# A change to a kernel

A Trainium2 kernel in raw Bass. Each change is traced through the code before it is run; then its result is given, and at the end why.

## The inputs

The reference program's inputs, by name, type and shape:

~~~text
x: float32 [2, 512, 512]
ctx_1024: float32 [2, 8192, 512]
mask_Bx1x1xS2_if1: int32 [2, 1, 1, 8192]
L0_xattn_Wq: float32 [512, 512]
L0_xattn_bq: float32 [512]
L0_xattn_Wk: float32 [512, 512]
L0_xattn_bk: float32 [512]
L0_xattn_Wv: float32 [512, 512]
L0_xattn_bv: float32 [512]
L0_xattn_Wo: float32 [512, 512]
L0_xattn_bo: float32 [512]
L0_attn_W_qkv: float32 [1536, 512]
L0_attn_b_qkv: float32 [1536]
L0_attn_W_lat: float32 [32, 32]
L0_attn_b_lat: float32 [32]
L0_attn_W_proj: float32 [512, 512]
L0_attn_b_proj: float32 [512]
L0_ffn_gate_w: float32 [16, 512]
L0_ffn_up_w: float32 [16, 2048, 512]
L0_ffn_up_b: float32 [16, 2048]
L0_ffn_gw: float32 [16, 2048, 512]
L0_ffn_gb: float32 [16, 2048]
L0_ffn_down_w: float32 [16, 512, 2048]
L0_ffn_down_b: float32 [16, 512]
L0_ffn_sh_gate_w: float32 [1024, 512]
L0_ffn_sh_up_w: float32 [1024, 512]
L0_ffn_sh_down_w: float32 [512, 1024]
~~~

## The kernel

This version passes the check below. Parts that the changes do not touch are left out, as marked.

~~~python
from collections import deque
from contextlib import ExitStack
import numpy as np
import concourse.bass as bass
from concourse import mybir
F32 = mybir.dt.float32
F32R = mybir.dt.float32r
I32 = mybir.dt.int32
U32 = mybir.dt.uint32
ALU = mybir.AluOpType
ACT = mybir.ActivationFunctionType
AX = mybir.AxisListType
P = 128
B, SQ, D = 2, 512, 512
T = B * SQ
TT = T // P
H, DH = 16, 32
G = D // P
J = P // DH
DC = D // P
SK = 8192
CK = 512
NCH = SK // CK
KT = CK // P
BG = B * G
# ... lines 26 to 30 left out
E, FF, CAP = 16, 2048, 128
SH = 1024
class Chain:
    def __init__(self, engine, sem):
        self.engine, self.sem, self.count = engine, sem, 0
# ... lines 36 to 41 left out
def program(nc, x, ctx_t, mask, wq, bq, wk, bk, wv, bv, ident_d, blocks_d, wo, bo, wqkv, bqkv, wlat, blat_c,
            blat_r, wmask_d, wproj, bproj, gate_w, up_w, gw, down_w, bias_d, pick_d, sh_gate, sh_up, sh_down, out):
    st = ExitStack()
    with st:
        def sem(name):
            return st.enter_context(nc.semaphore(name))
# ... lines 48 to 52 left out
        kh_d = dram("kh_d", [G, B * NCH, P, CK], F32)
        kl_d = dram("kl_d", [G, B * NCH, P, CK], F32)
        v_d = dram("v_d", [G, B * NCH, P, KT, P], F32)
        mask_d = dram("mask_d", [B * NCH, CK], F32)
        PS = st.enter_context(nc.psum_tensor("PS", [P, 8, 512], F32))
        X = st.enter_context(nc.sbuf_tensor("X", [P, TT, D], F32))
        ident = st.enter_context(nc.sbuf_tensor("ident", [P, P], F32))
# ... lines 60 to 64 left out
        s_var, s_root = sem("variance_ready"), sem("root_ready")
        def emit_root(act, tmp, k):
            act.wait_ge(s_var, k)
            nc.scalar.activation(tmp[:, :, 9], tmp[:, :, 8], ACT.Sqrt).then_inc(s_root, 1)
# ... lines 69 to 74 stand in the diff
                n = chain.mark(v.bn_aggr(tmp[:, i, 6:8], tmp[:, i, 0:6]))
            chain.engine.wait_ge(chain.sem, n)
            v.tensor_scalar(tmp[:, :, 8], tmp[:, :, 7], EPS, None, ALU.add).then_inc(s_var, 1)
            chain.engine.wait_ge(s_root, k)
            chain.link(v.reciprocal(tmp[:, :, 10], tmp[:, :, 9]))
            chain.link(v.tensor_tensor(tmp[:, :, 11], tmp[:, :, 8], tmp[:, :, 10], ALU.mult))
# ... lines 81 to 86 left out
        AT = st.enter_context(nc.sbuf_tensor("AT", [P, BG, SQ], F32))
        WO = st.enter_context(nc.sbuf_tensor("WO", [P, G, D], F32))
        attn = ExitStack()
        KS = [attn.enter_context(nc.sbuf_tensor("KS0", [P, J, CK], F32R))]
        QS = [attn.enter_context(nc.sbuf_tensor("QS0", [P, J, SQ], F32R))]
# ... lines 92 to 109 left out
                         mask_d[chunk].partition_broadcast(J).unsqueeze(0)).then_inc(s_kv[s], 16)
        def load_values(sp, s, N):
# ... lines 112 to 119 stand in the diff
        s_whi, s_wlo, s_qst = sem("w_hi_ready"), sem("w_lo_ready"), [sem(f"q_stored{i}") for i in range(2)]
        s_rows, s_rowst, s_dch = sem("rows_ready"), sem("rows_stored"), sem("dve_chain1")
        s_cx = [sem(f"ctx_in{i}") for i in range(2)]
        s_chi, s_clo = sem("ctx_hi_ready"), sem("ctx_lo_ready")
        s_kps, s_vps, s_kh, s_kl, s_vs = (sem(n) for n in (
            "k_psum_ready", "v_psum_ready", "k_hi_ready", "k_lo_ready", "v_ready"))
        s_kvst = [sem(f"kv_stored{i}") for i in range(2)]
        s_b, s_bp, s_bo = sem("bound_step"), sem("bound_product"), sem("output_bias_in")
        with ExitStack() as s1, nc.Block() as block:
            def sb(name, shape, dt=F32):
                return s1.enter_context(nc.sbuf_tensor(name, shape, dt))
            WKH, WKL, WVH, WVL = (sb(n, [P, DC, D], F32R) for n in ("WKH", "WKL", "WVH", "WVL"))
# ... lines 132 to 137 left out
            CH = [sb(f"CH{i}", [P, DC, CK], F32R) for i in range(2)]
            CL = [sb(f"CL{i}", [P, DC, CK], F32R) for i in range(2)]
            KH = [sb(f"KH{i}", [P, G, CK], F32R) for i in range(2)]
            KL = [sb(f"KL{i}", [P, G, CK], F32R) for i in range(2)]
            VS = [sb(f"VS{i}", [P, KT, D]) for i in range(2)]
            kx = sb("kx", [P, 4, BG])
            WK, WV = KL[1], VS[1]
            WQ, BO = WO, QQ[:, 0, :]
            CX = [AT[:, 0:DC], AT[:, DC:2 * DC]]
# ... lines 147 to 150 left out
            def _(sp):
                def load_ctx(n, s):
                    sp.wait_ge(s_clo, n + 1)
                    sp.dma_start(CX[s], ctx_t[n]).then_inc(s_cx[s], 16)
                def stores(n, s):
                    sp.wait_ge(s_kh, n * G + G)
                    sp.dma_start(kh_d[:, bass.ds(n, 1)].rearrange("g n p k -> p (g n) k"), KH[s][:].bitcast(F32)).then_inc(s_kvst[s], 16)
                    sp.wait_ge(s_kl, n * G + 2 * G)
                    sp.dma_start(kl_d[:, bass.ds(n, 1)].rearrange("g n p k -> p (g n) k"), KL[s][:].bitcast(F32)).then_inc(s_kvst[s], 16)
# ... lines 160 to 168 stand in the diff
                sp.dma_start(bk_s[:], bk).then_inc(s_small, 16)
                sp.dma_start(bv_s[:], bv.partition_broadcast(P)).then_inc(s_small, 16)
                sp.dma_start(WQ[:], wq).then_inc(s_wq, 16)
                sp.dma_start(WV[:], wv).then_inc(s_wv, 16)
                sp.dma_start(MI[:], mask).then_inc(s_mask, 16)
                sp.dma_start(CX[1], ctx_t[1]).then_inc(s_cx[1], 16)
# ... lines 175 to 200 left out
                sp.wait_ge(s_kvst[0], STORES + 1)
                load_queries(sp, 0, 0)
# ... lines 203 to 209 stand in the diff
                chain = Chain(dve, s_dch)
                def split(n, s):
                    dve.wait_ge(s_chi, n + 1)
                    v.tensor_tensor(CL[s][:], CX[s], CH[s][:].bitcast(F32), ALU.subtract).then_inc(s_clo, 1)
# ... lines 214 to 224 left out
                def largest(n):
                    dve.wait_ge(s_nrm, n + 1)
                    v.tensor_reduce(qn2[:, n:n + 1], PS[:, n % 2, :], AX.X, ALU.max).then_inc(s_nmax, 1)
                dve.sem_inc(s_clo, 2)
                dve.sem_inc(s_kl, G)
                dve.sem_inc(s_vs, KT)
# ... lines 231 to 240 stand in the diff
                key_max(0, 0)
                dve.wait_ge(s_whi, 2)
                v.tensor_tensor(WVL[:], WV[:], WVH[:].bitcast(F32), ALU.subtract).then_inc(s_wlo, 1)
                dve.wait_ge(s_mask, 16)
                v.tensor_scalar(MR, MI[:], 0, MASKED, ALU.is_equal, ALU.mult).then_inc(s_rows, 1)
                split(1, 1)
# ... lines 247 to 288 left out
                bound.link(v.tensor_reduce(kx[:, 3, 0:1], kx[:, 2, :], AX.X, ALU.max))
                values(n, s, 2)
                dve.wait_ge(s_bp, 2)
                bound.link(v.tensor_reduce(kx[0:1, 3, 1:2], PS[0:1, 1, 0:P], AX.X, ALU.max))
                bound.link(v.tensor_scalar(flag[:], kx[0:1, 3, 1:2], (BOUND / SCALE) ** 2, None, ALU.is_le))
                values(n, s, 3)
# ... lines 295 to 310 stand in the diff
                    key_high(0, 0, g)
                act.wait_ge(s_wlo, 1)
                for i in range(TT):
# ... lines 314 to 321 left out
                for n in range(BG):
# ... lines 323 to 327 left out
                    nc.scalar.activation(QH[:, n % 2, :], PS[:, 6 + n % 2, :], ACT.Identity,
                                         bias=bq_s[:, g:g + 1]).then_inc(s_qh, 1)
# ... lines 330 to 344 left out
            def _(pe):
                def keys(n, s):
                    pe.wait_ge(s_clo, n + 3)
                    for g in range(G):
                        pe.wait_ge(s_kl, n * G + g + 1)
                        terms = [(w, a, c) for c in range(DC) for w, a in ((WKH, CH), (WKH, CL), (WKL, CH))]
                        for k, (w, a, c) in enumerate(terms):
                            mm = pe.matmul(PS[:, g, :], w[:, c, g * P:(g + 1) * P], a[s][:, c, :],
                                           start=(k == 0), stop=(k == len(terms) - 1))
                        mm.then_inc(s_kps, 1)
                def values(n, s, t):
                    pe.wait_ge(s_vs, n * KT + t + 1)
                    terms = [(a, w, c) for c in range(DC) for a, w in ((CH, WVH), (CH, WVL), (CL, WVH))]
                    for k, (a, w, c) in enumerate(terms):
                        mm = pe.matmul(PS[:, G + t, :], a[s][:, c, t * P:(t + 1) * P], w[:, c, :],
                                       start=(k == 0), stop=(k == len(terms) - 1))
                    mm.then_inc(s_vps, 1)
                def norms(n):
                    pe.wait_ge(s_sq, n + 1)
                    if n >= 2:
# ... lines 365 to 372 stand in the diff
                    if i >= 2:
                        pe.wait_ge(s_xt, i - 1)
                    for c in range(DC):
                        m = pe.transpose(PS[:, 4 + i % 2, c * P:(c + 1) * P], XN[:, i, c * P:(c + 1) * P], ident[:])
                    m.then_inc(s_tp, 1)
                pe.wait_ge(s_wq, 16)
# ... lines 379 to 420 left out
        with ExitStack() as s4, nc.Block() as block:
# ... lines 422 to 457 left out
            def _(pe):
                with pe.If(pe.value_load(flag[0:1, 0:1]) == 0):
                    pe.sem_inc(s_mps, 1)
                    with pe.Fori(0, B) as b:
                        with pe.Fori(0, G) as g:
                            with pe.Fori(0, NCH // 2) as i:
                                for s in range(2):
                                    N = (b * G + g) * NCH + i * 2 + s
                                    pe.wait_ge(s_mq, (b * G + g) * (16 * J) + 16 * J)
                                    pe.wait_ge(s_mk[s], ((b * G + g) * (NCH // 2) + i) * 32 + 32)
                                    for k in range(KK):
                                        pe.wait_ge(s_mx, N * KK + 2 * KK - 8 + k + 1)
                                        q, j = divmod(k, J)
                                        pe.matmul(PS[:, k % 8, :], QM[:, j, q * P:(q + 1) * P], KC[s][:],
                                                  start=True, stop=True).then_inc(s_mps, 1)
            @block.vector
            def _(dve):
                v = nc.vector
                with dve.If(dve.value_load(flag[0:1, 0:1]) == 0):
# ... lines 477 to 481 left out
                    with dve.Fori(0, B) as b:
                        with dve.Fori(0, G) as g:
                            dve.wait_ge(s_mrow, b * G + g + 1)
                            v.memset(RM[:], -3e38).then_inc(s_mch, 1)
                            with dve.Fori(0, NCH // 2) as i:
                                for s in range(2):
                                    N = (b * G + g) * NCH + i * 2 + s
# ... lines 489 to 502 left out
        FS = SH // P
        NT = 5
        ORDER = ([f"wo{i}" for i in range(TT)] + [f"t2{i}" for i in range(4)]
                 + ["k00", "k01", "kl00", "k02", "kl01", "k03", "kl02", "q00", "kl03"] + [f"t2{i}" for i in range(4, TT)]
                 + ["q01", "q02", "q03"]
                 + ["v00", "v01", "v02", "v03", "k10"] + [f"vl0{t}" for t in range(NT)]
                 + ["pv00", "kl10", "k11", "pv01", "kl11", "k12", "pv02", "kl12", "k13", "kl13", "q10", "pv03", "q11", "q12",
                    "pv04", "q13"]
                 + [f"pj{i}" for i in range(4)] + [f"v1{g}" for g in GEN] + [f"t3{i}" for i in range(4)]
                 + [f"vl1{t}" for t in range(NT)] + ["gate0"]
# ... lines 513 to 519 stand in the diff
            bank, nth = HB[name]
            if nth:
                pe.wait_ge(s_free[bank], nth)
            return bank
        def filled(engine, name):
            bank, nth = HB[name]
            engine.wait_ge(s_full[bank], nth + 1)
            return bank
        def evicted(engine, name):
            bank, nth = HB[name]
            engine.wait_ge(s_free[bank], nth + 1)
# ... lines 531 to 562 left out
        BANK, SUMS = bank_tables()
# ... lines 564 to 576 left out
            def _(sp):
                for s in range(2):
                    sp.wait_ge(s_kvst[s], STORES * NC_ALL // 2 + 1)
                sp.dma_start(WO[:], wo).then_inc(s_wo, 16)
                sp.wait_ge(s_row, 4)
                for N in range(1, BG * NCH):
                    bg, n = divmod(N, NCH)
                    if n == 0:
                        if bg >= 2:
                            sp.wait_ge(s_s, (bg - 1) * 2 * GT)
                        load_queries(sp, bg % 2, bg)
                    if N >= 2:
                        sp.wait_ge(s_s, (N - 1) * UN)
                    load_keys(sp, N % 2, N, bg % B * NCH + n)
                    if N >= 2:
                        sp.wait_ge(s_pv, (N - 1) * KT)
                    load_values(sp, N % 2, N)
            @block.gpsimd
            def _(pool):
                for s in range(2):
                    pool.wait_ge(s_kvst[s], STORES * NC_ALL // 2 + 1)
                nc.gpsimd.memset(KS[1][3 * DH:P].bitcast(F32), 1.0).then_inc(s_row, 1)
                nc.gpsimd.memset(QS[1][3 * DH:P].bitcast(F32), 0.0).then_inc(s_row, 1)
# ... lines 600 to 722 left out
        FC = 4
        FT = FF // FC // P
        TB = TT // B
        h_d = dram("h_d", [T, D], F32)
        RAWS, PAIRS = 6, 5
        RAW = st.enter_context(nc.sbuf_tensor("RAW", [P, RAWS, 4, 512], F32))
        pick = st.enter_context(nc.sbuf_tensor("pick", [P, 4 * E + 2], F32))
        score = st.enter_context(nc.sbuf_tensor("score", [CAP, E], F32))
        token = st.enter_context(nc.sbuf_tensor("token", [CAP, E], U32))
        s_to, s_out, s_g0 = sem("topk_out"), sem("base_stored"), sem("first_gathered")
        XG0, BR, BT = AT[:, 0, :], WO[:, 0:3, :], AT[:, 1:4, :]
        s_raw = [sem(f"raw_weights_in{i}") for i in range(RAWS)]
        s_hi, s_lo, s_used = sem("weights_hi"), sem("weights_lo"), sem("weights_used")
        s_xh, s_xl, s_br, s_bs = sem("rows_hi"), sem("rows_lo"), sem("expert_biases_in"), sem("expert_biases_split")
        STEPS = E * FC
        TILES = [("g", 0), ("u", 0)]
        for S in range(STEPS):
            TILES += ([("g", S + 1), ("u", S + 1)] if S + 1 < STEPS else []) + [("d", S)]
        NTH = {tile: n for n, tile in enumerate(TILES)}
        EARLY = 3
        def load_raw(sp, n):
            kind, S = TILES[n]
            if n >= RAWS:
                sp.wait_ge(s_lo, n - RAWS + 1)
            src = {"g": gw, "u": up_w, "d": down_w}[kind]
            sp.dma_start(RAW[:, n % RAWS], src[S // FC, S % FC]).then_inc(s_raw[n % RAWS], 16)
        def weights_hi(act, n):
            act.wait_ge(s_raw[n % RAWS], 16 * (n // RAWS + 1))
            if n >= PAIRS:
                act.wait_ge(s_used, n - PAIRS + 1)
            nc.scalar.activation(WH[n % PAIRS][:], RAW[:, n % RAWS], ACT.Copy).then_inc(s_hi, 1)
        def weights_lo(dve, n):
            dve.wait_ge(s_hi, n + 1)
            nc.vector.tensor_tensor(WL3[n % PAIRS][:], RAW[:, n % RAWS], WH[n % PAIRS][:].bitcast(F32), ALU.subtract).then_inc(s_lo, 1)
        s_wk6, s_wq6, s_wv6, s_cst, s_lat, s_wp, s_gw = (sem(n) for n in (
            "window_key_weights_in", "window_query_weights_in", "window_value_weights_in", "middle_constants_in",
            "latent_weights_in", "projection_in", "gate_weights_in"))
        s_sg, s_su, s_sd = ([sem(f"shared_{n}_in{i}") for i in range(2)] for n in ("gate", "up", "down"))
# ... lines 761 to 767 left out
        with ExitStack() as s6:
            def sb(name, shape, dt=F32):
                return s6.enter_context(nc.sbuf_tensor(name, shape, dt))
            EX = sb("EX", [P, 6, 4, 512])
            WK6, WQ6, WV6 = (sb(n, [P, DC, D]) for n in ("WK6", "WQ6", "WV6"))
            VE = sb("VE", [P, G, EXT])
            XT2 = [sb(f"XT2{b}", [P, DC, SQ]) for b in range(B)]
            HS = sb("HS", [P, FS, SQ])
            BA, BLc, WL, GW = sb("BA", [P, 3 * G]), sb("BLc", [P, 1]), sb("WL", [P, P]), sb("GW", [P, DC, E])
            NX, LW, RW = (sb(n, [TILEQ, 2, 2 * G]) for n in ("NX", "LW", "RW"))
# ... lines 778 to 780 left out
        def se(name, shape, dt=F32):
            return s7.enter_context(nc.sbuf_tensor(name, shape, dt))
        WH, WL3 = [], []
# ... lines 784 to 788 left out
        BIAS, PICK = se("BIAS", [P, 3, 512], F32R), se("PICK", [P, 4 * E], F32R)
        SPARE = se("SPARE", [P, 512 - 4 * E])
        XEH, XEL = ([se(f"{n}{i}", [P, DC, CAP], F32R) for i in range(2)] for n in ("XEH", "XEL"))
        for i in range(4, PAIRS):
            weight_pair(i)
# ... lines 794 to 799 stand in the diff
            at = B * G * EXT
            VL = [low[:, at + b * NT * D:at + (b + 1) * NT * D].rearrange("p (t d) -> p t d", t=NT) for b in range(B)]
# ... lines 802 to 820 left out
            def _(sp):
# ... lines 822 to 851 left out
                for i in range(4):
                    evicted(sp, f"dn{i}")
                    sp.dma_start(out[i * P:(i + 1) * P, :], X[:, i, :]).then_inc(s_out, 16)
                filled(sp, "gate1")
                filled(sp, "g13")
                sp.dma_start(BR, bias_d).then_inc(s_br, 16)
# ... lines 858 to 863 stand in the diff
                pool.wait_ge(s_mh, 1)
                for k in range(2 * B):
                    q = slice(k % B * TB, (k % B + 1) * TB)
                    pool.wait_ge(s_var6, k + 1)
                    nc.gpsimd.tensor_tensor(tmp[:, q, 10], tmp[:, q, 8], minus_half[:], ALU.pow).then_inc(s_root6, 1)
                pool.wait_ge(s_to, 2)
# ... lines 870 to 875 stand in the diff
                    name = f"t{k}{i}"
                    pe.wait_ge(s_tok, ((k - 2) * B + i // TB) * TB + i % TB + 1)
                    bank = claim(pe, name)
                    for c in range(DC):
                        m = pe.transpose(PS[:, bank, c * P:(c + 1) * P], XN[:, i % TB, c * P:(c + 1) * P], ident[:])
                    m.then_inc(s_full[bank], 1)
                def product(name, w, src, f):
                    bank = claim(pe, name)
                    for c in range(DC):
                        m = pe.matmul(PS[:, bank, :], w[:, c, f * P:(f + 1) * P], src[:, c, :], start=(c == 0), stop=(c == DC - 1))
                    m.then_inc(s_full[bank], 1)
# ... lines 887 to 943 left out
                def gate(b, f):
                    if b == 0 and f % 4 == 0:
                        pe.wait_ge(s_sg[f // 4], 16)
                    product(f"g{b}{f}", SG[f // 4], XT7[b], f % 4)
                def up(b, f):
                    if b == 0 and f % 4 == 0:
                        pe.wait_ge(s_su[f // 4], 16)
                    product(f"u{b}{f}", SU[f // 4], XT7[b], f % 4)
                def down(i):
                    if i == 0:
                        pe.wait_ge(s_sd[0], 16)
                    if i % TB == 0:
                        evicted(pe, f"u{i // TB}{FS - 2}")
                    bank = claim(pe, f"dn{i}")
                    for f in range(FS):
                        if i == 0 and f == FS // 2:
                            pe.wait_ge(s_sd[1], 16)
                        if i % TB == 0 and f == FS - 1:
                            evicted(pe, f"u{i // TB}{f}")
                        m = pe.matmul(PS[:, bank, :], HS[:, f, i % TB * P:(i % TB + 1) * P], SD[f // 4][:, f % 4, :],
                                      start=(f == 0), stop=(f == FS - 1))
                    m.then_inc(s_full[bank], 1)
# ... lines 966 to 979 left out
                product("k03", WK6, XT2[0], 3)
                latent_keys(0, 2)
                pe.wait_ge(s_wq6, 16)
                product("q00", WQ6, XT2[0], 0)
                latent_keys(0, 3)
                for i in range(4, TT):
# ... lines 986 to 1003 stand in the diff
                product("k10", WK6, XT2[1], 0)
# ... lines 1005 to 1089 left out
                for f in range(FS):
                    gate(1, f)
                    up(1, f)
                down(4)
                down(5)
                pe.wait_ge(s_tk, 1)
                bank = claim(pe, "topk")
# ... lines 1097 to 1108 stand in the diff
                    bank = filled(act, f"t{k}{i}")
                    nc.scalar.activation(dst[:, :, i % TB * P:(i % TB + 1) * P],
                                         PS[:, bank, :].rearrange("p (c t) -> p c t", c=DC), ACT.Copy).then_inc(s_free[bank], 1)
                def biased(name, dst, part, g):
                    bank = filled(act, name)
                    nc.scalar.activation(dst, PS[:, bank, :], ACT.Identity,
                                         bias=BA[:, part * G + g:part * G + g + 1]).then_inc(s_free[bank], 1)
# ... lines 1116 to 1127 left out
                def exps(b, k):
# ... lines 1129 to 1132 left out
                    for jj in range(2):
                        for g in range(G):
                            c = jj * G + g
                            m = nc.scalar.activation(PW[h % 2][:, jj, g, :], SM[h % 2][:, jj, g, :], ACT.Exp,
                                                     bias=NX[:, h % 2, c:c + 1], accum_out=LW[:, h % 2, c:c + 1])
# ... lines 1138 to 1144 left out
                def silu(b, f):
                    if b and f == 0:
                        filled(act, "dn3")
                    bank = filled(act, f"g{b}{f}")
                    nc.scalar.activation(HS[:, f, :], PS[:, bank, :], ACT.Silu).then_inc(s_free[bank], 1)
# ... lines 1150 to 1218 left out
                for f in range(FS):
                    silu(1, f)
                act.wait_ge(s_br, 32)
                filled(act, "u17")
                nc.scalar.activation(PICK[:], pick[:, 0:4 * E], ACT.Copy).then_inc(s_bs, 1)
                nc.scalar.activation(BIAS[:], BR, ACT.Copy).then_inc(s_bs, 1)
                for n in range(EARLY):
# ... lines 1226 to 1231 stand in the diff
                chain = Chain(dve, s_c6)
                topk = Chain(dve, s_lt)
                def residual(names, tiles):
                    last = None
                    for name, i in zip(names, tiles):
                        bank = filled(dve, name)
# ... lines 1238 to 1241 left out
                        last = (name, i)
# ... lines 1243 to 1315 left out
                def hidden(b, f):
                    evicted(dve, f"g{b}{f}")
                    bank = filled(dve, f"u{b}{f}")
                    v.tensor_tensor(HS[:, f, :], PS[:, bank, :], HS[:, f, :], ALU.mult).then_inc(s_free[bank], 1)
# ... lines 1320 to 1410 left out
                v.tensor_tensor(BT, BR, BIAS[:].bitcast(F32), ALU.subtract).then_inc(s_bs, 1)
                dve.wait_ge(s_bs, 3)
                v.tensor_scalar(BT, BT, pick[:, 4 * E + 1:4 * E + 2], None, ALU.mult).then_inc(s_bs, 1)
                dve.wait_ge(s_bs, 4)
                v.scalar_tensor_tensor(BIAS[:], BIAS[:].bitcast(F32), pick[:, 4 * E:4 * E + 1], BT, ALU.mult, ALU.add
                                       ).then_inc(s_bs, 1)
# ... lines 1417 to 1598 stand in the diff
def by_partition(b):
    return np.ascontiguousarray(b.reshape(-1, P).T)
# ... lines 1601 to 1664 left out
~~~

## The check

Each version is built for the chip and then run in the instruction-level simulator with its race detector on. The run must end, and the outputs must be finite and agree with the reference within bounds. A version can fail by a data race, a semaphore race, a deadlock, NaN or inf, wrong values, a read of memory that it has not written, or a refusal by the build. The simulator fills memory that was never written with NaN and refuses most reads of bytes that still belong to an earlier tile.

## Change 1, to the kernel above

~~~diff
--- before.py
+++ after.py
@@ -69,6 +69,8 @@
         def emit_layernorm(chain, src, dst, tmp, ready, k):
             v = nc.vector
             for i in range(TT):
+                if i % 2 == 0:
+                    chain.engine.wait_ge(s_x[i // 2], 16)
                 n = chain.mark(v.bn_stats(tmp[:, i, 0:6], src[:, i, :]))
             chain.engine.wait_ge(chain.sem, n)
             for i in range(TT):
@@ -112,8 +114,9 @@
             sp.dma_start(VC[s][:], v_d.rearrange("g n p t d -> (g n) p t d")[N]).then_inc(s_v[s], 16)
         NC_ALL = B * NCH
         STORES = 16 * (2 + G)
-        s_x, s_wq, s_wk, s_wv, s_small, s_mask = (sem(n) for n in (
-            "x_in", "wq_in", "wk_in", "wv_in", "small_in", "mask_in"))
+        s_wq, s_wv, s_small, s_mask = (sem(n) for n in ("wq_in", "wv_in", "small_in", "mask_in"))
+        s_x, s_wk, s_c0 = ([sem(f"{n}_in{i}") for i in range(DC)] for n in ("x", "wk", "first_ctx"))
+        s_fhi, s_flo = sem("first_slices_hi"), sem("first_slices_lo")
         s_xn, s_tp, s_xt = sem("xn_ready"), sem("turned_ready"), sem("xt_ready")
         s_q, s_qh, s_ql, s_sq, s_nrm, s_nmax = (sem(n) for n in (
             "q_ready", "q_hi_ready", "q_lo_ready", "q_square_ready", "q_norm_ready", "q_norm_max"))
@@ -160,9 +163,11 @@
                     sp.wait_ge(s_vs, n * KT + 2 * KT)
                     for g in range(G):
                         sp.dma_start(v_d[g, n], VS[s][:, :, g * P:(g + 1) * P]).then_inc(s_kvst[s], 16)
-                sp.dma_start(WK[:].bitcast(F32), wk).then_inc(s_wk, 16)
-                sp.dma_start(CX[0], ctx_t[0]).then_inc(s_cx[0], 16)
-                sp.dma_start(X[:], x.rearrange("(i p) d -> p i d", p=P)).then_inc(s_x, 16)
+                for c in range(DC):
+                    sp.dma_start(WK[:, c].bitcast(F32), wk[:, c]).then_inc(s_wk[c], 16)
+                    sp.dma_start(CX[0][:, c], ctx_t[0][:, c]).then_inc(s_c0[c], 16)
+                for i in range(TT // 2):
+                    sp.dma_start(X[:, 2 * i:2 * i + 2], x[2 * i * P:(2 * i + 2) * P].rearrange("(i p) d -> p i d", p=P)).then_inc(s_x[i], 16)
                 sp.dma_start(ident[:], ident_d).then_inc(s_small, 16)
                 sp.dma_start(blocks[:], blocks_d).then_inc(s_small, 16)
                 sp.dma_start(bq_s[:], bq).then_inc(s_small, 16)
@@ -203,7 +208,15 @@
                 load_keys(sp, 0, 0, 0)
                 load_values(sp, 0, 0)
                 stores(NC_ALL - 2, 0)
-                stores(NC_ALL - 1, 1)
+                n, s = NC_ALL - 1, 1
+                sp.wait_ge(s_kh, n * G + G)
+                sp.dma_start(kh_d[:, n].rearrange("g p k -> p g k"), KH[s][:].bitcast(F32)).then_inc(s_kvst[s], 16)
+                sp.wait_ge(s_kl, n * G + 2 * G)
+                sp.dma_start(kl_d[:, n].rearrange("g p k -> p g k"), KL[s][:].bitcast(F32)).then_inc(s_kvst[s], 16)
+                for t in range(KT):
+                    sp.wait_ge(s_vs, n * KT + KT + t + 1)
+                    sp.dma_start(v_d[:, n, :, t, :].rearrange("g p d -> p g d"),
+                                 VS[s][:, t, :].rearrange("p (g d) -> p g d", g=G)).then_inc(s_kvst[s], 16)
             @block.vector
             def _(dve):
                 v = nc.vector
@@ -231,10 +244,20 @@
                 v.memset(ones[:], 1.0)
                 v.memset(RZ.bitcast(F32), 0.0).then_inc(s_rows, 1)
                 v.memset(RO.bitcast(F32), 1.0).then_inc(s_rows, 1)
-                dve.wait_ge(s_whi, 1)
-                v.tensor_tensor(WKL[:], WK[:].bitcast(F32), WKH[:].bitcast(F32), ALU.subtract).then_inc(s_wlo, 1)
-                split(0, 0)
-                dve.wait_ge(s_x, 16)
+                for c in range(DC):
+                    last = c == DC - 1
+                    if last:
+                        dve.wait_ge(s_whi, 1)
+                    else:
+                        dve.wait_ge(s_fhi, 2 * c + 1)
+                    v.tensor_tensor(WKL[:, c], WK[:, c].bitcast(F32), WKH[:, c].bitcast(F32), ALU.subtract
+                                    ).then_inc(s_wlo if last else s_flo, 1)
+                    if last:
+                        dve.wait_ge(s_chi, 1)
+                    else:
+                        dve.wait_ge(s_fhi, 2 * c + 2)
+                    v.tensor_tensor(CL[0][:, c], CX[0][:, c], CH[0][:, c].bitcast(F32), ALU.subtract
+                                    ).then_inc(s_clo if last else s_flo, 1)
                 emit_layernorm(chain, X, XN, tmp, s_xn, 1)
                 dve.wait_ge(s_small, 80)
                 key_lows(0, 0)
@@ -295,16 +318,19 @@
             @block.scalar
             def _(act):
                 def split(n, s, m):
-                    act.wait_ge(s_cx[s], m * 16 + 16)
+                    act.wait_ge(s_cx[s], m * 16 + 16 * s)
                     act.wait_ge(s_vps, n * KT + KT)
                     nc.scalar.activation(CH[s][:], CX[s], ACT.Copy).then_inc(s_chi, 1)
                 def key_high(n, s, g):
                     act.wait_ge(s_kps, n * G + g + 1)
                     nc.scalar.activation(KH[s][:, g, :], PS[:, g, :], ACT.Identity,
                                          bias=bk_s[:, g:g + 1]).then_inc(s_kh, 1)
-                act.wait_ge(s_wk, 16)
-                nc.scalar.activation(WKH[:], WK[:].bitcast(F32), ACT.Copy).then_inc(s_whi, 1)
-                split(0, 0, 0)
+                for c in range(DC):
+                    last = c == DC - 1
+                    act.wait_ge(s_wk[c], 16)
+                    nc.scalar.activation(WKH[:, c], WK[:, c].bitcast(F32), ACT.Copy).then_inc(s_whi if last else s_fhi, 1)
+                    act.wait_ge(s_c0[c], 16)
+                    nc.scalar.activation(CH[0][:, c], CX[0][:, c], ACT.Copy).then_inc(s_chi if last else s_fhi, 1)
                 emit_root(act, tmp, 1)
                 act.wait_ge(s_small, 80)
                 for g in range(G):
@@ -365,8 +391,18 @@
                         pe.wait_ge(s_nmax, n - 1)
                     pe.matmul(PS[:, n % 2, :], blocks[:], QQ[:, n % 2, :], start=True, stop=True).then_inc(s_nrm, 1)
                 pe.sem_inc(s_vps, 2 * KT)
-                pe.wait_ge(s_wlo, 1)
-                keys(0, 0)
+                for c in range(DC):
+                    if c < DC - 1:
+                        pe.wait_ge(s_flo, 2 * c + 2)
+                    else:
+                        pe.wait_ge(s_wlo, 1)
+                        pe.wait_ge(s_clo, 3)
+                    for g in range(G):
+                        for k, (w, a) in enumerate(((WKH, CH), (WKH, CL), (WKL, CH))):
+                            mm = pe.matmul(PS[:, g, :], w[:, c, g * P:(g + 1) * P], a[0][:, c, :],
+                                           start=(c == 0 and k == 0), stop=(c == DC - 1 and k == 2))
+                        if c == DC - 1:
+                            mm.then_inc(s_kps, 1)
                 pe.wait_ge(s_small, 80)
                 for i in range(TT):
                     pe.wait_ge(s_xn, i + 1)
@@ -513,7 +549,7 @@
                  + ["g00", "u00", "g01", "u01", "g02", "pv10", "u02", "g03", "pv11", "u03", "g04", "pv12", "u04", "g05",
                     "pv13", "u05", "g06", "pv14", "u06"]
                  + [f"pj{i}" for i in range(4, TT)] + ["g07", "u07", "dn0", "dn1"] + [f"t3{i}" for i in range(4, TT)] + ["gate1", "dn2", "dn3"]
-                 + [f"{w}1{f}" for f in range(FS) for w in "gu"] + ["dn4", "dn5", "topk", "dn6", "dn7", "rows0"])
+                 + [f"{w}1{f}" for f in range(FS) for w in "gu"] + ["dn4", "dn5", "topk", "dn6", "rows0", "dn7"])
         HB = {name: (i % 4, i // 4) for i, name in enumerate(ORDER)}
         s_full, s_free = [sem(f"bank{k}_full") for k in range(4)], [sem(f"bank{k}_evicted") for k in range(4)]
         def claim(pe, name):
@@ -794,6 +830,179 @@
         GE, HE = ([se(f"{n}{i}", [CAP, 512]) for i in range(2)] for n in ("GE", "HE"))
         HTH, HTL = ([se(f"{n}{i}", [P, FT, CAP], F32R) for i in range(2)] for n in ("HTH", "HTL"))
         YO = [se(f"YO{i}", [CAP, D]) for i in range(2)]
+        s_g1, s_ga, s_gb = sem("second_gathered"), sem("tokens_gathered"), sem("last_tokens_gathered")
+        s_si, s_hid, s_t, s_hth, s_htl, s_xt, s_y, s_sc = (sem(n) for n in (
+            "expert_silu", "expert_hidden", "hidden_turned", "hidden_hi", "hidden_lo",
+            "expert_rows_turned", "expert_output", "expert_scattered"))
+        XG = [XG0] + [AT[:, i, :] for i in range(2, 8)] + [X[:, i, :] for i in range(TT)] + [WO[:, 3, :]]
+        def experts_sync(sp):
+            for n in range(RAWS, len(TILES)):
+                load_raw(sp, n)
+        def experts_gpsimd(pool):
+            def gather(e, landed):
+                nc.gpsimd.indirect_dma_start(XG[e], None, h_d, bass.IndirectOffsetOnAxis(ap=token[:, e:e + 1], axis=0)
+                                             ).then_inc(landed, 16)
+            pool.wait_ge(s_bs, 5)
+            gather(1, s_g1)
+            for e in range(2, 7):
+                gather(e, s_ga)
+            pool.wait_ge(s_out, 16 * TT)
+            for e in range(7, E):
+                gather(e, s_gb)
+            for e in range(E):
+                pool.wait_ge(s_y, e + 1)
+                if e:
+                    pool.wait_ge(s_sc, 16 * e)
+                nc.gpsimd.indirect_dma_start(out, bass.IndirectOffsetOnAxis(ap=token[:, e:e + 1], axis=0), YO[e % 2][:], None,
+                                             compute_op=ALU.add).then_inc(s_sc, 16)
+            pool.wait_ge(s_sc, 16 * E)
+        def experts_tensor(pe):
+            def bias(bank, column, part):
+                pe.matmul(PS[:, bank, :], PICK[:, column:column + 1].to_broadcast([P, CAP]), BIAS[:, part, :], start=True, stop=False)
+            def rows_product(kind, S, bank):
+                e, k = divmod(S, FC)
+                n = NTH[kind, S]
+                bias(bank, e * FC + k, 0 if kind == "g" else 1)
+                pe.wait_ge(s_lo, n + 1)
+                hi, lo = WH[n % PAIRS], WL3[n % PAIRS]
+                terms = [(x, w, c) for c in range(DC) for x, w in ((XEH, hi), (XEH, lo), (XEL, hi))]
+                for i, (x, w, c) in enumerate(terms):
+                    m = pe.matmul(PS[:, bank, :], x[e % 2][:, c, :], w[:, c, :], start=False, stop=i == len(terms) - 1)
+                m.then_inc(s_used, 1)
+            def gate(S):
+                if S >= 2:
+                    pe.wait_ge(s_si, S - 1)
+                if S == 0:
+                    evicted(pe, "rows0")
+                elif S % FC == 0:
+                    pe.wait_ge(s_xl, S // FC)
+                rows_product("g", S, S % 2)
+            def up(S):
+                if S >= 2:
+                    pe.wait_ge(s_hid, S - 1)
+                rows_product("u", S, 2 + S % 2)
+            def turn_hidden(S):
+                pe.wait_ge(s_hid, S + 1)
+                if S:
+                    pe.wait_ge(s_htl, S)
+                for f in range(FT):
+                    m = pe.transpose(PS[:, 4, f * P:(f + 1) * P], HE[S % 2][:, f * P:(f + 1) * P], ident[:])
+                m.then_inc(s_t, 1)
+            def down(S):
+                e, k = divmod(S, FC)
+                n = NTH["d", S]
+                bank = 5 + e % 2
+                if k == 0:
+                    if e >= 2:
+                        pe.wait_ge(s_y, e - 1)
+                    bias(bank, e * FC, 2)
+                pe.wait_ge(s_lo, n + 1)
+                pe.wait_ge(s_htl, S + 1)
+                hi, lo = WH[n % PAIRS], WL3[n % PAIRS]
+                terms = [(h, w, f) for f in range(FT) for h, w in ((HTH, hi), (HTH, lo), (HTL, hi))]
+                for i, (h, w, f) in enumerate(terms):
+                    m = pe.matmul(PS[:, bank, :], h[S % 2][:, f, :], w[:, f, :], start=False,
+                                  stop=k == FC - 1 and i == len(terms) - 1)
+                m.then_inc(s_used, 1)
+            def turn_rows(e):
+                if e == 1:
+                    pe.wait_ge(s_g1, 16)
+                elif e < 7:
+                    pe.wait_ge(s_ga, 16 * 5)
+                else:
+                    pe.wait_ge(s_gb, 16 * (E - 7))
+                if e >= 2:
+                    pe.wait_ge(s_xl, e - 1)
+                for c in range(DC):
+                    m = pe.transpose(PS[:, 7, c * P:(c + 1) * P], XG[e][:, c * P:(c + 1) * P], ident[:])
+                m.then_inc(s_xt, 1)
+            pe.wait_ge(s_bs, 5)
+            for name in ("dn5", "dn6", "dn7"):
+                evicted(pe, name)
+            gate(0)
+            up(0)
+            for S in range(STEPS):
+                if S + 1 < STEPS:
+                    gate(S + 1)
+                turn_hidden(S)
+                if S + 1 < STEPS:
+                    up(S + 1)
+                down(S)
+                if S % FC == 1 and S // FC + 1 < E:
+                    turn_rows(S // FC + 1)
+        def experts_scalar(act):
+            def silu(S):
+                act.wait_ge(s_used, NTH["g", S] + 1)
+                if S >= 2:
+                    act.wait_ge(s_hid, S - 1)
+                nc.scalar.activation(GE[S % 2][:], PS[:, S % 2, :], ACT.Silu).then_inc(s_si, 1)
+            def hidden_hi(S):
+                act.wait_ge(s_t, S + 1)
+                if S >= 2:
+                    act.wait_ge(s_used, NTH["d", S - 2] + 1)
+                nc.scalar.activation(HTH[S % 2][:], PS[:, 4, :].rearrange("p (f t) -> p f t", f=FT), ACT.Copy).then_inc(s_hth, 1)
+            def rows_hi(e):
+                act.wait_ge(s_xt, e)
+                if e >= 2:
+                    act.wait_ge(s_used, NTH["u", (e - 1) * FC - 1] + 1)
+                nc.scalar.activation(XEH[e % 2][:], PS[:, 7, :].rearrange("p (c t) -> p c t", c=DC), ACT.Copy).then_inc(s_xh, 1)
+            def split(n):
+                if EARLY <= n < len(TILES):
+                    weights_hi(act, n)
+            for n in range(EARLY, 4):
+                split(n)
+            filled(act, "dn7")
+            for n in range(4, PAIRS):
+                split(n)
+            silu(0)
+            for S in range(STEPS):
+                if S % FC == 2 and S // FC + 1 < E:
+                    rows_hi(S // FC + 1)
+                split(3 * S + PAIRS)
+                hidden_hi(S)
+                split(3 * S + PAIRS + 1)
+                if S + 1 < STEPS:
+                    silu(S + 1)
+                split(3 * S + PAIRS + 2)
+        def experts_vector(dve):
+            v = nc.vector
+            def hidden(S):
+                dve.wait_ge(s_si, S + 1)
+                dve.wait_ge(s_used, NTH["u", S] + 1)
+                if S >= 2:
+                    dve.wait_ge(s_t, S - 1)
+                v.tensor_tensor(HE[S % 2][:], PS[:, 2 + S % 2, :], GE[S % 2][:], ALU.mult).then_inc(s_hid, 1)
+            def hidden_lo(S):
+                dve.wait_ge(s_hth, S + 1)
+                v.tensor_tensor(HTL[S % 2][:], PS[:, 4, :].rearrange("p (f t) -> p f t", f=FT), HTH[S % 2][:].bitcast(F32),
+                                ALU.subtract).then_inc(s_htl, 1)
+            def rows_lo(e):
+                dve.wait_ge(s_xh, e + 1)
+                v.tensor_tensor(XEL[e % 2][:], PS[:, 7, :].rearrange("p (c t) -> p c t", c=DC), XEH[e % 2][:].bitcast(F32),
+                                ALU.subtract).then_inc(s_xl, 1)
+            def output(e):
+                dve.wait_ge(s_used, NTH["d", e * FC + FC - 1] + 1)
+                if e >= 2:
+                    dve.wait_ge(s_sc, 16 * (e - 1))
+                v.tensor_scalar(YO[e % 2][:], PS[:, 5 + e % 2, :], score[:, e:e + 1], None, ALU.mult).then_inc(s_y, 1)
+            def split(n):
+                if EARLY <= n < len(TILES):
+                    weights_lo(dve, n)
+            for n in range(EARLY, PAIRS):
+                split(n)
+            hidden(0)
+            for S in range(STEPS):
+                if S % FC == 0 and S:
+                    output(S // FC - 1)
+                if S % FC == 2 and S // FC + 1 < E:
+                    rows_lo(S // FC + 1)
+                split(3 * S + PAIRS)
+                hidden_lo(S)
+                split(3 * S + PAIRS + 1)
+                if S + 1 < STEPS:
+                    hidden(S + 1)
+                split(3 * S + PAIRS + 2)
+            output(E - 1)
         with nc.Block() as block:
             low = RAW[:, 0:5].rearrange("p a c k -> p (a c k)")
             KE = [low[:, b * G * EXT:(b + 1) * G * EXT].rearrange("p (g k) -> p g k", g=G) for b in range(B)]
@@ -858,6 +1067,7 @@
                 for i in range(4, TT):
                     evicted(sp, f"dn{i}")
                     sp.dma_start(out[i * P:(i + 1) * P, :], X[:, i, :]).then_inc(s_out, 16)
+                experts_sync(sp)
             @block.gpsimd
             def _(pool):
                 nc.gpsimd.memset(minus_half[:], -0.5).then_inc(s_mh, 1)
@@ -870,6 +1080,7 @@
                 pool.wait_ge(s_h8, 32)
                 nc.gpsimd.indirect_dma_start(XG0, None, h_d, bass.IndirectOffsetOnAxis(ap=token[:, 0:1], axis=0)
                                              ).then_inc(s_g0, 16)
+                experts_gpsimd(pool)
             @block.tensor
             def _(pe):
                 def turn(k, i):
@@ -986,18 +1197,18 @@
                     turn(2, i)
                 for g in range(1, G):
                     product(f"q0{g}", WQ6, XT2[0], g)
+                pe.wait_ge(s_wv6, 16)
+                product("v00", WV6, XT2[0], 0)
                 pe.wait_ge(s_ke, G)
                 evicted(pe, "q03")
                 scores(0, 0)
-                pe.wait_ge(s_wv6, 16)
+                product("v01", WV6, XT2[0], 1)
                 slot(0, 0)
-                product("v00", WV6, XT2[0], 0)
                 slot(0, 1)
-                product("v01", WV6, XT2[0], 1)
+                product("v02", WV6, XT2[0], 2)
                 slot(0, 2)
-                product("v02", WV6, XT2[0], 2)
+                product("v03", WV6, XT2[0], 3)
                 slot(0, 3)
-                product("v03", WV6, XT2[0], 3)
                 slot(0, 4)
                 for i in range(4, TT):
                     evicted(pe, f"t2{i}")
@@ -1097,12 +1308,13 @@
                 pe.transpose(PS[:, bank, 0:E], TV[:], ident[0:E, 0:E])
                 pe.transpose(PS[:, bank, E:2 * E], TF[:], ident[0:E, 0:E]).then_inc(s_full[bank], 1)
                 down(6)
-                down(7)
                 pe.wait_ge(s_g0, 16)
                 bank = claim(pe, "rows0")
                 for c in range(DC):
                     m = pe.transpose(PS[:, bank, c * P:(c + 1) * P], XG0[:, c * P:(c + 1) * P], ident[:])
                 m.then_inc(s_full[bank], 1)
+                down(7)
+                experts_tensor(pe)
             @block.scalar
             def _(act):
                 def turned(k, i, dst):
@@ -1226,6 +1438,7 @@
                     weights_hi(act, n)
                 bank = filled(act, "rows0")
                 nc.scalar.activation(XEH[0][:], PS[:, bank, :].rearrange("p (c t) -> p c t", c=DC), ACT.Copy).then_inc(s_xh, 1)
+                experts_scalar(act)
             @block.vector
             def _(dve):
                 v = nc.vector
@@ -1417,182 +1630,13 @@
                 dve.wait_ge(s_h8, 32)
                 for i in range(5, TT):
                     weights_lo(dve, i - 5)
+                    if i == TT - 1:
+                        bank = filled(dve, "rows0")
+                        dve.wait_ge(s_xh, 1)
+                        v.tensor_tensor(XEL[0][:], PS[:, bank, :].rearrange("p (c t) -> p c t", c=DC), XEH[0][:].bitcast(F32),
+                                        ALU.subtract).then_inc(s_free[bank], 1)
                     add_down(i)
-                bank = filled(dve, "rows0")
-                dve.wait_ge(s_xh, 1)
-                v.tensor_tensor(XEL[0][:], PS[:, bank, :].rearrange("p (c t) -> p c t", c=DC), XEH[0][:].bitcast(F32),
-                                ALU.subtract).then_inc(s_xl, 1)
-        s_g1, s_ga, s_gb = sem("second_gathered"), sem("tokens_gathered"), sem("last_tokens_gathered")
-        s_si, s_hid, s_t, s_hth, s_htl, s_xt, s_y, s_sc = (sem(n) for n in (
-            "expert_silu", "expert_hidden", "hidden_turned", "hidden_hi", "hidden_lo",
-            "expert_rows_turned", "expert_output", "expert_scattered"))
-        XG = [XG0] + [AT[:, i, :] for i in range(2, 8)] + [X[:, i, :] for i in range(TT)] + [WO[:, 3, :]]
-        with nc.Block() as block:
-            @block.sync
-            def _(sp):
-                for n in range(RAWS, len(TILES)):
-                    load_raw(sp, n)
-            @block.gpsimd
-            def _(pool):
-                def gather(e, landed):
-                    nc.gpsimd.indirect_dma_start(XG[e], None, h_d, bass.IndirectOffsetOnAxis(ap=token[:, e:e + 1], axis=0)
-                                                 ).then_inc(landed, 16)
-                pool.wait_ge(s_to, 2)
-                gather(1, s_g1)
-                for e in range(2, 7):
-                    gather(e, s_ga)
-                pool.wait_ge(s_out, 16 * TT)
-                for e in range(7, E):
-                    gather(e, s_gb)
-                for e in range(E):
-                    pool.wait_ge(s_y, e + 1)
-                    if e:
-                        pool.wait_ge(s_sc, 16 * e)
-                    nc.gpsimd.indirect_dma_start(out, bass.IndirectOffsetOnAxis(ap=token[:, e:e + 1], axis=0), YO[e % 2][:], None,
-                                                 compute_op=ALU.add).then_inc(s_sc, 16)
-                pool.wait_ge(s_sc, 16 * E)
-            @block.tensor
-            def _(pe):
-                def bias(bank, column, part):
-                    pe.matmul(PS[:, bank, :], PICK[:, column:column + 1].to_broadcast([P, CAP]), BIAS[:, part, :], start=True, stop=False)
-                def rows_product(kind, S, bank):
-                    e, k = divmod(S, FC)
-                    n = NTH[kind, S]
-                    bias(bank, e * FC + k, 0 if kind == "g" else 1)
-                    pe.wait_ge(s_lo, n + 1)
-                    hi, lo = WH[n % PAIRS], WL3[n % PAIRS]
-                    terms = [(x, w, c) for c in range(DC) for x, w in ((XEH, hi), (XEH, lo), (XEL, hi))]
-                    for i, (x, w, c) in enumerate(terms):
-                        m = pe.matmul(PS[:, bank, :], x[e % 2][:, c, :], w[:, c, :], start=False, stop=i == len(terms) - 1)
-                    m.then_inc(s_used, 1)
-                def gate(S):
-                    if S >= 2:
-                        pe.wait_ge(s_si, S - 1)
-                    if S % FC == 0:
-                        pe.wait_ge(s_xl, S // FC + 1)
-                    rows_product("g", S, S % 2)
-                def up(S):
-                    if S >= 2:
-                        pe.wait_ge(s_hid, S - 1)
-                    rows_product("u", S, 2 + S % 2)
-                def turn_hidden(S):
-                    pe.wait_ge(s_hid, S + 1)
-                    if S:
-                        pe.wait_ge(s_htl, S)
-                    for f in range(FT):
-                        m = pe.transpose(PS[:, 4, f * P:(f + 1) * P], HE[S % 2][:, f * P:(f + 1) * P], ident[:])
-                    m.then_inc(s_t, 1)
-                def down(S):
-                    e, k = divmod(S, FC)
-                    n = NTH["d", S]
-                    bank = 5 + e % 2
-                    if k == 0:
-                        if e >= 2:
-                            pe.wait_ge(s_y, e - 1)
-                        bias(bank, e * FC, 2)
-                    pe.wait_ge(s_lo, n + 1)
-                    pe.wait_ge(s_htl, S + 1)
-                    hi, lo = WH[n % PAIRS], WL3[n % PAIRS]
-                    terms = [(h, w, f) for f in range(FT) for h, w in ((HTH, hi), (HTH, lo), (HTL, hi))]
-                    for i, (h, w, f) in enumerate(terms):
-                        m = pe.matmul(PS[:, bank, :], h[S % 2][:, f, :], w[:, f, :], start=False,
-                                      stop=k == FC - 1 and i == len(terms) - 1)
-                    m.then_inc(s_used, 1)
-                def turn_rows(e):
-                    if e == 1:
-                        pe.wait_ge(s_g1, 16)
-                    elif e < 7:
-                        pe.wait_ge(s_ga, 16 * 5)
-                    else:
-                        pe.wait_ge(s_gb, 16 * (E - 7))
-                    pe.wait_ge(s_xl, e)
-                    for c in range(DC):
-                        m = pe.transpose(PS[:, 7, c * P:(c + 1) * P], XG[e][:, c * P:(c + 1) * P], ident[:])
-                    m.then_inc(s_xt, 1)
-                pe.wait_ge(s_bs, 5)
-                gate(0)
-                up(0)
-                for S in range(STEPS):
-                    if S + 1 < STEPS:
-                        gate(S + 1)
-                    turn_hidden(S)
-                    if S + 1 < STEPS:
-                        up(S + 1)
-                    down(S)
-                    if S % FC == 1 and S // FC + 1 < E:
-                        turn_rows(S // FC + 1)
-            @block.scalar
-            def _(act):
-                def silu(S):
-                    act.wait_ge(s_used, NTH["g", S] + 1)
-                    if S >= 2:
-                        act.wait_ge(s_hid, S - 1)
-                    nc.scalar.activation(GE[S % 2][:], PS[:, S % 2, :], ACT.Silu).then_inc(s_si, 1)
-                def hidden_hi(S):
-                    act.wait_ge(s_t, S + 1)
-                    if S >= 2:
-                        act.wait_ge(s_used, NTH["d", S - 2] + 1)
-                    nc.scalar.activation(HTH[S % 2][:], PS[:, 4, :].rearrange("p (f t) -> p f t", f=FT), ACT.Copy).then_inc(s_hth, 1)
-                def rows_hi(e):
-                    act.wait_ge(s_xt, e)
-                    if e >= 2:
-                        act.wait_ge(s_used, NTH["u", (e - 1) * FC - 1] + 1)
-                    nc.scalar.activation(XEH[e % 2][:], PS[:, 7, :].rearrange("p (c t) -> p c t", c=DC), ACT.Copy).then_inc(s_xh, 1)
-                def split(n):
-                    if EARLY <= n < len(TILES):
-                        weights_hi(act, n)
-                for n in range(EARLY, PAIRS):
-                    split(n)
-                silu(0)
-                for S in range(STEPS):
-                    if S % FC == 2 and S // FC + 1 < E:
-                        rows_hi(S // FC + 1)
-                    split(3 * S + PAIRS)
-                    hidden_hi(S)
-                    split(3 * S + PAIRS + 1)
-                    if S + 1 < STEPS:
-                        silu(S + 1)
-                    split(3 * S + PAIRS + 2)
-            @block.vector
-            def _(dve):
-                v = nc.vector
-                def hidden(S):
-                    dve.wait_ge(s_si, S + 1)
-                    dve.wait_ge(s_used, NTH["u", S] + 1)
-                    if S >= 2:
-                        dve.wait_ge(s_t, S - 1)
-                    v.tensor_tensor(HE[S % 2][:], PS[:, 2 + S % 2, :], GE[S % 2][:], ALU.mult).then_inc(s_hid, 1)
-                def hidden_lo(S):
-                    dve.wait_ge(s_hth, S + 1)
-                    v.tensor_tensor(HTL[S % 2][:], PS[:, 4, :].rearrange("p (f t) -> p f t", f=FT), HTH[S % 2][:].bitcast(F32),
-                                    ALU.subtract).then_inc(s_htl, 1)
-                def rows_lo(e):
-                    dve.wait_ge(s_xh, e + 1)
-                    v.tensor_tensor(XEL[e % 2][:], PS[:, 7, :].rearrange("p (c t) -> p c t", c=DC), XEH[e % 2][:].bitcast(F32),
-                                    ALU.subtract).then_inc(s_xl, 1)
-                def output(e):
-                    dve.wait_ge(s_used, NTH["d", e * FC + FC - 1] + 1)
-                    if e >= 2:
-                        dve.wait_ge(s_sc, 16 * (e - 1))
-                    v.tensor_scalar(YO[e % 2][:], PS[:, 5 + e % 2, :], score[:, e:e + 1], None, ALU.mult).then_inc(s_y, 1)
-                def split(n):
-                    if EARLY <= n < len(TILES):
-                        weights_lo(dve, n)
-                for n in range(EARLY, PAIRS):
-                    split(n)
-                hidden(0)
-                for S in range(STEPS):
-                    if S % FC == 0 and S:
-                        output(S // FC - 1)
-                    if S % FC == 2 and S // FC + 1 < E:
-                        rows_lo(S // FC + 1)
-                    split(3 * S + PAIRS)
-                    hidden_lo(S)
-                    split(3 * S + PAIRS + 1)
-                    if S + 1 < STEPS:
-                        hidden(S + 1)
-                    split(3 * S + PAIRS + 2)
-                output(E - 1)
+                experts_vector(dve)
 def by_contraction(w):
     n, k = w.shape
     return np.ascontiguousarray(w.T.reshape(k // P, P, n).transpose(1, 0, 2))
~~~

### Trace

1. The diff, in order.
- `emit_layernorm`: a wait on `s_x[i // 2]` every second tile.
- Semaphores: `s_x`, `s_wk` become lists of 4; `s_c0`, `s_fhi`, `s_flo` are new.
- Sync loads: `WK` and `CX[0]` by slice, `X` by tile pairs. The last `stores` is unrolled, with V by `t`.
- Vector, scalar and tensor prologues by slice `c`; the s=0 threshold on `s_cx` changes.
- `ORDER`: `rows0` moves before `dn7`.
- The expert block becomes `experts_*` functions called inside the preceding block, so a block boundary disappears.
- PE: `v00..v03` interleave differently with scores and slots; `rows0` precedes `down(7)`.
- DVE: `XEL[0]` is made before `add_down(7)` and increments `s_free`, not `s_xl`.

2. Layernorm. Pairs 0..3 each give `s_x[i]` 16; tiles 0,1 wait `s_x[0]`, tiles 6,7 wait `s_x[3]`. TT/2 = 4 = DC, so the list length fits. A later call would find the semaphores still at 16. Closed.

3. Act prologue. For c=0, `WKH[:,0]` gives `s_fhi` 1 and `CH[0][:,0]` gives 2; c=2 gives 5 and 6; c=3 gives `s_whi` 1 and `s_chi` 1. DVE waits 2c+1 and 2c+2: 1,2; 3,4; 5,6; then `s_whi` 1 and `s_chi` 1. One engine makes all `s_fhi` increments, and the Trainium skill gives ScalarE and VectorE as strict FIFO. Every value names one instruction.

4. PE prologue. `s_flo` reaches 2, 4, 6; PE waits 2c+2, which covers WKL and CL of that slice. At c=3 it waits `s_wlo` 1 and `s_clo` 3; the DVE made `s_clo` 2 first, so 3 means the last CL slice. Is the accumulation broken by rotating g inside c? Each g has its own bank 0..3, with `start` only at c=0, k=0 and `stop` at c=3, k=2. A start clears its own bank only, as the Trainium skill states for zero regions in "PSUM — Partial Sum Buffer". The order of terms within a bank is unchanged. The dropped `s_kl` wait was met by the DVE's `sem_inc(s_kl, G)`, and these are the block's first writes of those banks.

5. `s_cx`. CX[0]'s first load now signals `s_c0`, so `s_cx[0]` starts one load short. `m * 16 + 16 * s` gives 16 for s=0, m=1 and 16 for s=1, m=0. Both match. `load_ctx(2, 0)` waits `s_clo` 3, reached after the last subtract read CX[0]. No early overwrite.

6. Final stores. kh 16, kl 16, four V stores of 16: 96 = STORES = 16*6. V tile t waits `s_vs` n*KT+KT+t+1 with KT pre-added, so t=0 means the first tile and t=3 equals the former n*KT+2*KT. Shapes: `v_d[:, n, :, t, :]` is [G,P,P], turned to p,g,d, against `VS` as p,(g d). They agree.

7. V products. `ORDER` keeps q03, v00, v01, v02, v03, k10. v00 claims the bank of t27, v01 that of q01, v02 of q02, v03 of q03. All those precede the scores, so no claim waits on a slot. k10, which needs v00 evicted, is still after slot(0,4). `s_wv6` is only a weight load into its own buffer. No cycle shows.

8. End of `ORDER`. With dn4 on bank k: dn5 k+1, topk k+2, dn6 k+3, rows0 k, dn7 k+1. PE: down(6), `s_g0`, claim rows0 (dn4 evicted), transposes, down(7) (dn5 evicted). DVE: `add_down(5)`, `add_down(6)`, `weights_lo(2)`, then rows0 and `s_xh` 1, then `add_down(7)`. Act makes weights_hi 0..2, then XEH. Could DVE block PE? rows0 needs only dn4 evicted and the gather, which needs `s_to` and `s_h8`, neither waiting on dn7. It proceeds.

9. Expert banks 0..3 without the barrier. PE waits for dn5, dn6, dn7 and rows0 to be evicted; the topk bank is not named. Its bytes feed the scores and tokens signalled by `s_to` 2; pool waits for that before gather 0, and PE waits `s_g0`. The topk eviction lines are left out; on the printed chain that bank is read before PE goes on. Banks 4..7 served the middle attention, whose results flow through projection and shared experts into dn7.

10. `s_xl`. `rows_lo(1)` now gives 1. gate(4) waits S//FC = 1, gate(60) waits 15. `turn_rows(2)` waits 1, and `turn_rows(15)` waits 14, protecting bank 7. gate(0) waits rows0's `s_free`. All shifted consistently.

11. Buffers reused without the barrier. XEH/XEL[0] are now written before down(7) ends. Allocation after EX: pair = 16 KiB, so if three pairs cover EX's 48 KiB, pair 3 covers WK6 and WQ6, BIAS+PICK+SPARE (8 KiB) cover WV6, and XEH/XEL (8 KiB) fall in VE. None is read by down. Pair 4 and GE/HE/HTH would reach XT2 and HS, which down(7) reads. Act does `filled(act, "dn7")` before weights_hi(4) and silu(0), and DVE follows through `s_hi` 5 and `s_si`. Pair 3 is taken before dn7 and lands on old weights. Lines 784-788 are left out, so this layout is an inference.

12. Gathers. XG[1] and XG[2] are AT[:,2] and AT[:,3], inside BT. `pool.wait_ge(s_bs, 5)` follows the last BT read. e=3..6 write AT[:,4:8]; `s_bs` 5 follows act's `filled(act, "u17")`, so every shared gate and up product is over. Would dn6 or dn7 read AT[:,4:8]? `down` reads HS and SD, and SD's placement is left out. e=7..14 write X after `s_out` 128 = 8 stores of 16; scatters into `out` follow the same wait. e=15 uses WO[:,3], and BR is WO[:,0:3].

13. Raw loads n>=6 wait `s_lo` n-5, so RAW[0] is reused after weights_lo(0). Act then: weights_hi(3), dn7, weights_hi(4), silu(0); DVE split(3), split(4), hidden(0). PE's gate(0), up(0), gate(1) need `s_lo` 1,2,3; up(1) 4; down(0) 5. No cycle. `s_xt` is rebound before the block, and no printed line there uses the old one.

14. Weighing. No printed line yields a certain fault. The riskiest new access is the early gather into AT[:,2:8], closed by `pool.wait_ge(s_bs, 5)` so far as printed; next are the expert writes over HS, closed by `filled(act, "dn7")`. The remaining doubt is the unseen placement of SD and the weight pairs, where a race would show. The forecast is a pass.

Verdict before the run: it passes the check (chance of passing: 75 in 100).

### Result

The version passed the check. It also gave the right result on a Trainium2 chip.

## Why change 1 passed

A near version read memory that it had not written, or went out of bounds:

~~~text
RuntimeError: Attempt to read data for sbuf tensor XT20 (id: 79) accessed memory that's potentially conflicting with
  - WH4 (line 818, 
~~~

From that version to this one:

~~~diff
--- before.py
+++ after.py
@@ -950,5 +950,8 @@
                 if EARLY <= n < len(TILES):
                     weights_hi(act, n)
-            for n in range(EARLY, PAIRS):
+            for n in range(EARLY, 4):
+                split(n)
+            filled(act, "dn7")
+            for n in range(4, PAIRS):
                 split(n)
             silu(0)
~~~

The riskiest place is the boundary that vanished. The removed `with nc.Block() as block:` kept every write of the later expert block after the shared experts; only early ones, such as `weights_hi` for 0 to 2, came before it. Now `experts_scalar(act)` continues on the same queue, while expert buffers may lie on bytes of the earlier phase's buffers, as `WH4` does on `XT20`.

In the near version `for n in range(EARLY, PAIRS)` ran `weights_hi` for 3 and 4 with no wait on the down products. `weights_hi(4)` waits only on its raw load, because 4 is below `PAIRS`. Its message says a read of `XT20` met bytes of `WH4`, which is the tensor that this call writes. The overlap therefore comes from the message; `weight_pair` and `EXT` are left out.

The reader is not named. Act had already passed `filled(act, "u17")` and `filled(act, "rows0")`, and PE issues `rows0` after `down(6)`. The Trainium skill says matmuls complete in program order, so the PE work left before the experts is `down(7)`. Likely it reads `XT20` as its weights; the definition of `SD` is left out.

This version writes pair 3 first and then runs `filled(act, "dn7")`, which is met when the last matmul of `down(7)` completes. Only then do pair 4 and `silu(0)` follow. DVE comes behind through `s_hi` and `s_si`. The near version on a chip: not run.

The trace in hindsight. The forecast was right. Step 11 decided it: it placed pair 4 on `XT2` and named `filled(act, "dn7")`.

Step 14 is off in emphasis: it ranks the gathers first and ties the wait to "expert writes over HS", where the message names `XT20`.

Among the steps that rested on left-out lines: step 9 (the topk eviction, and the use of banks 4 to 7), step 11 (the layout), and step 12 (`SD`'s place against `AT[:, 4:8]`). The pass shows no fault there in the simulator, and the message confirms the overlap of `WH4` with `XT20`. The chip run gave the right result, which does not prove each order.

To carry over. When a block boundary is removed between two phases whose buffers share SBUF bytes, check for each buffer first written in the later phase that its writer waits for the last reader of the earlier tensor there, and not merely for its own input.
